# A change to a kernel

A Trainium2 kernel in raw Bass. Each change is traced through the code before it is run; then its result is given, and at the end why.

## The inputs

From the reference program:

~~~python
kernel_name = 'mk_adaln_attn_ffn_d1_seqx_r8_3a2bba'
~~~

The reference program's inputs, by name, type and shape:

~~~text
x: float32 [4, 256, 256]
fside_BxSxS_0: float32 [4, 256, 256]
cond_512: float32 [4, 64]
L0_cond_w: float32 [256]
L0_cond_u: float32 [256]
L0_attn_key: float32 [2, 256, 256]
L0_attn_value: float32 [2, 256, 256]
L0_attn_Wqkv: float32 [768, 256]
L0_attn_bqkv: float32 [768]
L0_attn_Wproj: float32 [256, 256]
L0_attn_bproj: float32 [256]
L0_cond2_w: float32 [256]
L0_cond2_u: float32 [256]
L0_ffn_gate_w: float32 [64, 256]
L0_ffn_gate_bias: float32 [64]
L0_ffn_w1: float32 [64, 64, 256]
L0_ffn_w2: float32 [64, 256, 64]
L0_ffn_shared_up: float32 [256, 256]
L0_ffn_shared_down: float32 [256, 256]
~~~

## The kernel

This version passes the check below. Parts that the changes do not touch are left out, as marked.

~~~python
from contextlib import ExitStack
import concourse.bass as bass
from concourse import mybir
P = 128
B, S, C = 4, 256, 256
TOK = B * S
KC = C // P
H, HD = 16, 16
HB = H // KC
QT = S // P
E, I = 64, 64
G, GT, TOPK = 8, 4, 6
EG = E // G
# ... lines 14 to 19 stand in the diff
MAXROW = 96
# ... lines 21 to 26 stand in the diff
F32 = mybir.dt.float32
F32R = mybir.dt.float32r
I32 = mybir.dt.int32
ALU = mybir.AluOpType
ACT = mybir.ActivationFunctionType
AX_X = mybir.AxisListType.X
V_W1, V_U1, V_W2, V_U2, V_BQ, V_BK, V_BP = (KC * n for n in range(7))
# ... lines 34 to 39 stand in the diff
        def sem(name):
            return ctx.enter_context(nc.semaphore(name))
        ps = ctx.enter_context(nc.psum_tensor("ps", [P, 8, 512], F32))
        x_sb = sb("x_sb", [P, KC, TOK])
        f_sb = sb("f_sb", [P, KC, TOK])
        vec = sb("vec", [P, NVEC])
        cond_sb = sb("cond_sb", [P, B, TD])
        wi = sb("wi", [P, KC, 3 * C])
        wo = sb("wo", [P, KC, C])
        gw = sb("gw", [P, KC, E])
# ... lines 50 to 59 stand in the diff
        tf = sb("tf", [P, B])
        thalf = sb("thalf", [P, B])
# ... lines 62 to 65 left out
        clip = sb("clip", [P, 4, KC, S])
        gkv = clip[:, 0:2]
        ex = sb("ex", [P, 4, KC, S])
# ... lines 69 to 74 left out
        den2 = sb("den2", [P, 3, KC, S])
        hid1 = sb("hid1", [P, KC, S])
        qk_hi = sb("qk_hi", [P, 2, KC, S], F32R)
        qk_lo = sb("qk_lo", [P, 2, KC, S], F32R)
        v_aug = sb("v_aug", [P, 2, QT, H, 32])
        fill = sb("fill", [P, S])
        q_st = sb("q_st", [P, SLOTS, HB, S], F32R)
        k_st = sb("k_st", [P, SLOTS, HB, S], F32R)
# ... lines 83 to 91 left out
        ex2 = sb("ex2", [P, KC, S])
        hid2 = sb("hid2", [P, KC, S])
        hid_hi = sb("hid_hi", [P, KC, TOK], F32R)
        hid_lo = sb("hid_lo", [P, KC, TOK], F32R)
# ... lines 96 to 113 left out
        masked = sb("masked", [P, QT, E + 2])
        etop = sb("etop", [P, QT, 8])
        erep = sb("erep", [P, QT, E + 2])
        wsel = sb("wsel", [P, QT, E])
        wsum = sb("wsum", [P, QT])
# ... lines 119 to 132 stand in the diff
        ld_vec, ld_w, ld_gate = sem("ld_vec"), sem("ld_w"), sem("ld_gate")
        fill_ready, ld_fill = sem("fill_ready"), sem("ld_fill")
# ... lines 135 to 143 stand in the diff
        ln1_ready, lnsum1_ready, rec1_ready, hid1_ready = sem("ln1_ready"), sem("lnsum1_ready"), sem("rec1_ready"), sem("hid1_ready")
        misc_full = [sem(f"misc_full{i}") for i in range(2)]
        misc_free = [sem(f"misc_free{i}") for i in range(2)]
        qk_hi_ready, qk_lo_ready, v_ready = sem("qk_hi_ready"), sem("qk_lo_ready"), sem("v_ready")
        s_ready, max_ready, nmax_hi_ready, nmax_lo_ready = sem("s_ready"), sem("max_ready"), sem("nmax_hi_ready"), sem("nmax_lo_ready")
        t_ready, prob_ready, pv_ready, o_raw_ready = sem("t_ready"), sem("prob_ready"), sem("pv_ready"), sem("o_raw_ready")
# ... lines 150 to 158 stand in the diff
            return (KC * b + half) % SLOTS
        def turn(b, half):
            return (KC * b + half) // SLOTS + 1
        def bank_s(n):
            return ps[:, n % 2, :].rearrange("p (t k) -> p t k", t=QT)
        def bank_t(n):
            return ps[:, 2 + n % 2, :].rearrange("p (t q) -> p t q", t=QT)
# ... lines 166 to 168 left out
        for b in range(B):
            nxt, last = b + 1 < B, b > 0
# ... lines 171 to 182 left out
        def job_bank(job):
            return ps[:, 6 + job_no[job] % 2, :]
# ... lines 185 to 190 left out
        def job_wait(eng, job):
            n = job_no[job]
# ... lines 193 to 202 stand in the diff
            return slice(b * S, (b + 1) * S)
        block = ctx.enter_context(nc.Block())
        @block.sync
        def _(sp):
            sp.dma_start(vec[:], vecs).then_inc(ld_vec, 16)
            sp.dma_start(cond_sb[:], cond.partition_broadcast(P)).then_inc(ld_vec, 16)
            for b in range(B):
                sp.dma_start(f_sb[:, :, tok(b)], fT[:, :, tok(b)]).then_inc(ld_f[b], 16)
                sp.dma_start(x_sb[:, :, tok(b)], xT[:, :, tok(b)]).then_inc(ld_x[b], 16)
                if b == 0:
                    sp.dma_start(wi[:], w_in).then_inc(ld_w, 16)
                    sp.dma_start(bvb[:], bv.partition_broadcast(P)).then_inc(ld_w, 16)
                    sp.dma_start(wo[:], w_out).then_inc(ld_w, 16)
                    sp.wait_ge(fill_ready, 2)
                    for st, r0, r1 in ((q_st, STACK, MAXROW), (k_st, STACK, MAXROW), (k_st, MAXROW, MAXROW + 2)):
                        sp.dma_start(st[r0:r1].rearrange("p n h s -> p (n h) s").bitcast(F32),
# ... lines 219 to 224 stand in the diff
                        sp.wait_ge(ready, 4 * b + 2 * w + 2)
                        sp.dma_start(qk_dram[w, b, :, n].rearrange("t d (h s) -> (d h) t s", s=S),
                                     part[:, w].bitcast(F32)).then_inc(st_qk[w], 16)
            def load_stack(w, b, half):
                n = slot(b, half)
                sp.wait_ge(st_qk[w], 32 * (b + 1))
                if turn(b, half) > 1:
                    sp.wait_ge(t_ready, HB * (KC * b + half - SLOTS + 1))
# ... lines 233 to 240 left out
            def load_rows(b, half):
                for n, (src, ready) in enumerate(((nmax_hi, nmax_hi_ready), (nmax_lo, nmax_lo_ready))):
                    sp.wait_ge(ready, KC * b + half + 1)
                    dst = q_st[MAXROW + n:MAXROW + n + 1, slot(b, half)]
                    sp.dma_start(dst.rearrange("p h (t q) -> p (h t) q", t=QT).bitcast(F32),
                                 src[:, half, :].bitcast(F32)).then_inc(ld_rows[slot(b, half)], 16)
# ... lines 247 to 250 left out
            for b in range(B):
# ... lines 252 to 255 left out
                        load_stack(w, b + 1, 0)
# ... lines 257 to 273 stand in the diff
                    sp.dma_start(out[:, oc, half * HT:(half + 1) * HT], res[:, oc, half, :]).then_inc(st_out, 16)
            sp.wait_ge(st_out, 16 * 2 * KC)
        @block.gpsimd
        def _(pool):
            g = nc.gpsimd
            g.memset(ident[:], 0.0).then_inc(pool_const, 1)
# ... lines 280 to 290 stand in the diff
                pool.wait_ge(ex_ready, 4 * b + 3)
                if b > 0:
                    pool.wait_ge(bwd_ready, 8 * b)
                g.tensor_tensor(ekv[:], ex[:, 0], f, ALU.mult).then_inc(pool_pre, 1)
                for n in range(2):
                    g.tensor_tensor(gk[:, n], gk[:, n], ex[:, 0], ALU.subtract).then_inc(pool_pre, 1)
                for n in range(2):
                    pool.wait_ge(pool_pre, 5 * b + 2 + n)
                    g.tensor_tensor(gkv[:, n], gk[:, n], f, ALU.mult).then_inc(pool_pre, 1)
# ... lines 300 to 325 left out
            for b in range(B):
# ... lines 327 to 333 left out
                if b > 0:
# ... lines 335 to 359 stand in the diff
            a.preload_act_table_set("natural_log_exp_and_others")
# ... lines 361 to 412 left out
            def evacuate_o_ch(b):
                job_wait(sc, ("oc", b))
                if b > 0:
                    n = job_no[("proj", b - 1)]
                    sc.wait_ge(misc_full[n % 2], n // 2 + 1)
                a.activation(o_ch[:], job_bank(("oc", b)).rearrange("p (t q) -> p t q", t=KC), ACT.Copy).then_inc(o_ch_ready, 1)
                sc.wait_ge(o_ch_ready, b + 1)
                sc.sem_inc(job_free(("oc", b)), 1)
            def second_exp(b):
                sc.wait_ge(clip2_ready, b + 1)
                a.activation(ex2[:], ex2[:], ACT.Exp, scale=-1.0).then_inc(ex2_ready, 1)
                sc.wait_ge(den_ready, 2 * b + 2)
                a.activation(den2[:, b % 3], den2[:, b % 3], ACT.Ln).then_inc(lne2_ready, 1)
                sc.wait_ge(ex2_ready, b + 1)
                a.activation(ex2[:], ex2[:], ACT.Ln, bias=1.0).then_inc(lne2_ready, 1)
            def second_rec(b):
                sc.wait_ge(lnsum2_ready, b + 1)
                a.activation(den2[:, b % 3], den2[:, b % 3], ACT.Exp, scale=-1.0).then_inc(rec2_ready, 1)
            def round_hidden(b):
                sc.wait_ge(hid2_ready, b + 1)
                a.activation(hid_hi[:, :, tok(b)], hid2[:], ACT.Copy).then_inc(hid_hi_ready, 1)
# ... lines 434 to 464 stand in the diff
            exponentials(1)
# ... lines 466 to 470 left out
            for b in range(B):
# ... lines 472 to 484 left out
                if b > 0:
                    evacuate_o_ch(b - 1)
# ... lines 487 to 494 stand in the diff
                if b > 0:
                    second_rec(b - 1)
# ... lines 497 to 500 left out
                if b > 0:
# ... lines 502 to 513 stand in the diff
                if b > 1:
                    evacuate_w(b - 2)
                if b + 3 < B:
                    exponentials(b + 3)
# ... lines 518 to 566 stand in the diff
            TT = v.tensor_tensor
            v.memset(fill[0:MAXROW], 0.0).then_inc(fill_ready, 1)
            v.memset(fill[MAXROW:P], 1.0).then_inc(fill_ready, 1)
# ... lines 570 to 577 stand in the diff
                    dve.wait_ge(ex_ready, 4 * b)
                    dve.wait_ge(esum_ready, 4 * b)
                f = f_sb[:, :, tok(b)]
                v.tensor_scalar(clip[:, 0], f, 30.0, None, ALU.min).then_inc(clip_ready, 1)
                for n, u in enumerate((V_U1, V_U2)):
                    for c in range(KC):
                        v.tensor_scalar(clip[:, 1 + n, c], f[:, c], vec[:, u + c:u + c + 1], 30.0,
                                        ALU.add, ALU.min).then_inc(clip_ready, 1)
                dve.wait_ge(ld_x[b], 16)
                v.tensor_scalar(clip[:, 3], x_sb[:, :, tok(b)], -41.0, None, ALU.max).then_inc(clip_ready, 1)
# ... lines 588 to 682 left out
            def normalise(b):
                for qt in range(QT):
                    job = ("ot", b, qt)
                    job_wait(dve, job)
                    src = job_bank(job).rearrange("p (h c) -> p h c", c=32)
                    if b > 0 and qt == 0:
                        n = job_no[("oc", b - 1)]
                        dve.wait_ge(misc_full[n % 2], n // 2 + 1)
                    v.reciprocal(rsum[:, qt], src[:, :, HD]).then_inc(rsum_ready, 1)
                    dve.wait_ge(rsum_ready, QT * b + qt + 1)
                    TT(o_tok[:, qt], src[:, :, 0:HD], rsum[:, qt].unsqueeze(2).broadcast_to([P, H, HD]),
                       ALU.mult).then_inc(o_tok_ready, 1)
                    dve.wait_ge(o_tok_ready, QT * b + qt + 1)
                    dve.sem_inc(job_free(job), 1)
            def residual(b):
                job = ("proj", b)
                job_wait(dve, job)
                for c in range(KC):
                    v.scalar_tensor_tensor(x1[:, c, tok(b)], job_bank(job)[:, c * S:(c + 1) * S],
                                           vec[:, V_BP + c:V_BP + c + 1], x_sb[:, c, tok(b)], ALU.add,
                                           ALU.add).then_inc(x1_ready, 1)
                dve.wait_ge(x1_ready, KC * (b + 1))
                dve.sem_inc(job_free(job), 1)
                if b > 0:
                    dve.wait_ge(lnsum2_ready, b)
                v.tensor_scalar(ex2[:], x1[:, :, tok(b)], -41.0, None, ALU.max).then_inc(clip2_ready, 1)
            def hidden2(b):
                dve.wait_ge(rec2_ready, b + 1)
                dve.wait_ge(numden_ready, 4 * b + 4)
                if b > 0:
                    dve.wait_ge(hid_hi_ready, b)
                    dve.wait_ge(hid_lo_ready, b)
                    n = job_no[("gate", b - 1)]
                    dve.wait_ge(misc_full[n % 2], n // 2 + 1)
                v.scalar_tensor_tensor(hid2[:], num2[:, b % 3], cfac[:, b:b + 1], den2[:, b % 3], ALU.mult,
                                       ALU.mult).then_inc(hid2_ready, 1)
            def router(b):
                count = [b * ROUTE_STEPS]
                def step(ins):
                    ins.then_inc(route, 1)
                    count[0] += 1
                def settled():
                    dve.wait_ge(route, count[0])
# ... lines 726 to 790 left out
                settled()
                step(v.tensor_reduce(wsum[:], wsel[:], AX_X, ALU.add))
                yield
                settled()
                step(v.tensor_scalar(wsum1[:], wsum[:], 1e-20, None, ALU.add))
                yield
                settled()
# ... lines 798 to 822 stand in the diff
            first_sums(1)
# ... lines 824 to 840 left out
            route_last = iter(())
            for b in range(B):
# ... lines 843 to 875 left out
                next(route_last, None)
                if b > 0:
                    residual(b - 1)
                if nxt2:
                    scans(b + 2, 0, 6, 8)
                if nxt:
# ... lines 882 to 890 stand in the diff
                    scans(b + 2, 1, 0, 6)
                if b > 0:
                    hidden2(b - 1)
# ... lines 894 to 896 left out
                    num_den(b + 2, 0)
# ... lines 898 to 966 stand in the diff
            def project(b, name):
# ... lines 968 to 970 left out
                w = "qkv".index(name) * C
                for t in range(KC):
                    for c in range(KC):
# ... lines 974 to 976 left out
                        last = mm(job_bank(job)[:, t * S:(t + 1) * S], weights, tokens, start=(c == 0),
                                  stop=(c == KC - 1))
                last.then_inc(job_sem(job), 1)
            def scores(b, h):
# ... lines 981 to 985 left out
                for qt in range(QT):
                    last = mm(bank_s(n)[:, qt], q_st[0:MAXROW, slot(b, h // HB), h % HB, qt * P:(qt + 1) * P],
# ... lines 988 to 1026 left out
            def turn_normalised(b):
# ... lines 1028 to 1030 left out
                for c in range(KC):
                    for qt in range(QT):
                        last = nc.tensor.transpose(job_bank(job)[:, c * S + qt * P:c * S + (qt + 1) * P],
                                                   o_tok[:, qt, c * HB:(c + 1) * HB].rearrange("p h d -> p (h d)"), ident[:])
                last.then_inc(job_sem(job), 1)
            def project_out(b):
                job = ("proj", b)
                job_begin(pe, job)
                pe.wait_ge(o_ch_ready, b + 1)
                for t in range(KC):
                    for c in range(KC):
                        last = mm(job_bank(job)[:, t * S:(t + 1) * S], wo[:, c, t * P:(t + 1) * P], o_ch[:, c, :],
                                  start=(c == 0), stop=(c == KC - 1))
                last.then_inc(job_sem(job), 1)
            def gate(b):
                job = ("gate", b)
                job_begin(pe, job)
                pe.wait_ge(ld_gate, 32)
                pe.wait_ge(hid2_ready, b + 1)
                for t in range(QT):
                    for c in range(KC):
                        last = mm(job_bank(job)[:, t * E:(t + 1) * E], hid2[:, c, t * P:(t + 1) * P], gw[:, c, :],
                                  start=(c == 0), stop=(c == KC - 1))
                last.then_inc(job_sem(job), 1)
# ... lines 1055 to 1063 stand in the diff
                project(0, name)
            pe.wait_ge(ident_ready, 1)
            pe.wait_ge(dve_const, 1)
            pe.wait_ge(ld_fill, 48)
            def second_half(b):
# ... lines 1069 to 1078 left out
                    values(b - 1, 2)
                scores(b, HB + 2)
# ... lines 1081 to 1114 stand in the diff
                second_half(b)
                if b + 1 < B:
# ... lines 1117 to 1141 left out
                if b + 1 < B:
# ... lines 1143 to 1153 stand in the diff
                    gate(b - 1)
                values(b, 1)
                if b > 1:
                    turn_weights(b - 2)
            for h in range(HB + 2, H):
# ... lines 1159 to 1215 stand in the diff
    from concourse.bass_utils import run_bass_kernel_spmd
# ... lines 1217 to 1221 left out
    wqkv = arr("L0_attn_Wqkv").reshape(KC, HB, 3, HD, C)
# ... lines 1223 to 1225 left out
    cols = [arr("L0_cond_w"), arr("L0_cond_u"), arr("L0_cond2_w"), arr("L0_cond2_u"), bqkv[0], bqkv[1],
            arr("L0_attn_bproj")]
    up = np.concatenate([arr("L0_ffn_shared_up"), arr("L0_ffn_w1").reshape(E * I, C)])
    down = np.concatenate([arr("L0_ffn_shared_down").T, arr("L0_ffn_w2").transpose(0, 2, 1).reshape(E * I, C)])
    up = up.reshape(NT, P, KC, P).transpose(0, 3, 2, 1).reshape(NT, P, C)
# ... lines 1231 to 1240 left out
        "tiles": np.concatenate([up, down.reshape(NT, P, C)], axis=2),
# ... lines 1242 to 1250 left out
~~~

## The check

Each version is built for the chip and then run in the instruction-level simulator with its race detector on. The run must end, and the outputs must be finite and agree with the reference within bounds. A version can fail by a data race, a semaphore race, a deadlock, NaN or inf, wrong values, a read of memory that it has not written, or a refusal by the build. The simulator fills memory that was never written with NaN and refuses most reads of bytes that still belong to an earlier tile. The race detector takes semaphore waits and drains, with what follows from them, as order. Queue order serves between TensorE's matmuls and transposes, except in the row-tile case below; on another engine it does not order a compute instruction's write after an earlier compute instruction's read, whatever the distance. It also counts as data races, when nothing orders them, two engines on one PSUM bank and 32-partition quadrant, reads included; two matmuls from different row tiles of one tiling mode into one bank and quadrant; and two Pool instructions in which different Q7 cores both read or both write the same 16 partitions, the cores being counted from each operand's start partition. A wait on an engine's compute instruction covers its earlier compute instructions. Most reads of SBUF or PSUM bytes last written under another tensor's name are refused, padding included.

## Change 1, to the kernel above

~~~diff
--- before.py
+++ after.py
@@ -14,6 +14,8 @@
 TILES = E * I // P
 SHARED = 256 // P
 NT = TILES + SHARED
+UNITS = 2 * NT
+HEAD = 18
 TD = 64
 ROLE = 4
 STACK = ROLE * HD
@@ -21,6 +23,7 @@
 HT = 512
 SCALE = float(HD) ** 0.5
 SLOTS = 3
+RING = 4
 PRING = 8
 BIG = 1.0e30
 NONE = -3.0e38
@@ -34,6 +37,7 @@
 NVEC = 7 * KC
 def bass_adaln_attn_ffn(nc, xT, fT, cond, vecs, w_in, w_out, gate_w, bv, gate_bias, tiles, out):
     qk_dram = nc.dram_tensor("qk_split", (2, B, KC, 2, HD, HB * S), F32, kind="Internal").ap()
+    gates = nc.dram_tensor("gates", (NT, 2, TOK), F32, kind="Internal").ap()
     with ExitStack() as ctx:
         def sb(name, shape, dt=F32):
             return ctx.enter_context(nc.sbuf_tensor(name, shape, dt))
@@ -50,10 +54,7 @@
         bvb = sb("bvb", [P, C])
         gbb = sb("gbb", [P, E])
         ident = sb("ident", [P, P])
-        selval = sb("selval", [P, P])
-        sel_i = sb("sel_i", [P, P], I32)
-        tile_i = sb("tile_i", [P, TILES], I32)
-        tile_no = sb("tile_no", [P, TILES])
+        unity = sb("unity", [2 * SHARED, TOK])
         tsum = sb("tsum", [P, B])
         tex = sb("tex", [P, B])
         tden = sb("tden", [P, B])
@@ -119,14 +120,13 @@
         wsum1 = sb("wsum1", [P, QT])
         wrec = sb("wrec", [P, QT])
         wful = sb("wful", [P, QT, E])
-        wsplit = sb("wsplit", [P, QT, 2 * E])
-        w_ch = sb("w_ch", [P, TOK], F32R)
-        raw = clip[:, 0:2].rearrange("p k c s -> p k (c s)")
-        t_hi = k_st[:, 2, 0:4].rearrange("p (k n) s -> p k (n s)", k=2)
-        t_lo = k_st[:, 2, 4:8].rearrange("p (k n) s -> p k (n s)", k=2)
-        sel = k_st[:, 0, 0].rearrange("p (k m) -> p k m", k=2)
+        w_ch = sb("w_ch", [E, TOK])
+        raw = clip[:].rearrange("p k c s -> p k (c s)")
+        spread = ex[:].rearrange("p k c s -> p k (c s)")
+        t_hi = k_st[:, 2].rearrange("p (k n) s -> p k (n s)", k=RING)
+        t_lo = q_st[:, 2].rearrange("p (k n) s -> p k (n s)", k=RING)
         relu, sq, act = (scan[:, 2 * n:2 * n + 2].rearrange("p k c s -> p k (c s)") for n in range(3))
-        act_hi, act_lo = (q_st[:, 2, 4 * n:4 * n + 4].rearrange("p (k n) s -> p k (n s)", k=2) for n in range(2))
+        act_hi, act_lo = (x[:].rearrange("p k c s -> p k (c s)") for x in (qk_hi, qk_lo))
         res = f_sb[:].rearrange("p c (k s) -> p c k s", k=2)
         ld_f = [sem(f"ld_f{b}") for b in range(B)]
         ld_x = [sem(f"ld_x{b}") for b in range(B)]
@@ -135,9 +135,11 @@
         st_qk = [sem(f"st_qk{w}") for w in range(2)]
         ld_stack = [sem(f"ld_stack{n}") for n in range(SLOTS)]
         ld_rows = [sem(f"ld_rows{n}") for n in range(SLOTS)]
-        ld_raw = [sem(f"ld_raw{i}") for i in range(2)]
+        ld_raw = [sem(f"ld_raw{i}") for i in range(RING)]
+        ld_spread = [sem(f"ld_spread{i}") for i in range(RING)]
+        unity_ready, st_unity, st_gates = sem("unity_ready"), sem("st_unity"), sem("st_gates")
         st_out = sem("st_out")
-        pool_const, dve_const, ident_ready, tile_no_ready = sem("pool_const"), sem("dve_const"), sem("ident_ready"), sem("tile_no_ready")
+        pool_const, dve_const, ident_ready = sem("pool_const"), sem("dve_const"), sem("ident_ready")
         tsum_ready, setup_exp, setup_step, decay_ready = sem("tsum_ready"), sem("setup_exp"), sem("setup_step"), sem("decay_ready")
         clip_ready, ex_ready, pool_pre, esum_ready = sem("clip_ready"), sem("ex_ready"), sem("pool_pre"), sem("esum_ready")
         fwd_ready, bwd_ready, numden_ready, den_ready = sem("fwd_ready"), sem("bwd_ready"), sem("numden_ready"), sem("den_ready")
@@ -150,9 +152,8 @@
         rsum_ready, o_tok_ready, o_ch_ready, x1_ready = sem("rsum_ready"), sem("o_tok_ready"), sem("o_ch_ready"), sem("x1_ready")
         clip2_ready, ex2_ready, lne2_ready, lnsum2_ready, rec2_ready = sem("clip2_ready"), sem("ex2_ready"), sem("lne2_ready"), sem("lnsum2_ready"), sem("rec2_ready")
         hid2_ready, hid_hi_ready, hid_lo_ready = sem("hid2_ready"), sem("hid_hi_ready"), sem("hid_lo_ready")
-        gex_ready, route, wsplit_ready, w_ch_ready = sem("gex_ready"), sem("route"), sem("wsplit_ready"), sem("w_ch_ready")
-        up_hi_ready, up_lo_ready, dn_hi_ready, dn_lo_ready = sem("up_hi_ready"), sem("up_lo_ready"), sem("dn_hi_ready"), sem("dn_lo_ready")
-        sel_ready, h_ready, wb_ready, relu_ready = sem("sel_ready"), sem("h_ready"), sem("wb_ready"), sem("relu_ready")
+        gex_ready, route, wful_ready, w_ch_ready = sem("gex_ready"), sem("route"), sem("wful_ready"), sem("w_ch_ready")
+        t_hi_ready, t_lo_ready, h_ready, relu_ready = sem("t_hi_ready"), sem("t_lo_ready"), sem("h_ready"), sem("relu_ready")
         sq_ready, act_ready, act_hi_ready, act_lo_ready = sem("sq_ready"), sem("act_ready"), sem("act_hi_ready"), sem("act_lo_ready")
         down_done, res_ready = sem("down_done"), sem("res_ready")
         def slot(b, half):
@@ -193,10 +194,8 @@
             eng.wait_ge(misc_full[n % 2], n // 2 + 1)
         def job_free(job):
             return misc_free[job_no[job] % 2]
-        def bank_h(half):
-            return ps[:, half, :]
-        def bank_w(half):
-            return ps[:, 6 + half, :]
+        def bank_h(k):
+            return ps[:, k, :]
         def bank_acc(oc, half):
             return ps[:, 2 + 2 * oc + half, :]
         def tok(b):
@@ -219,6 +218,23 @@
                                      fill[r0:r1].unsqueeze(1).broadcast_to([r1 - r0, SLOTS * HB, S])).then_inc(ld_fill, 16)
             sp.dma_start(gw[:], gate_w).then_inc(ld_gate, 16)
             sp.dma_start(gbb[:], gate_bias.partition_broadcast(P)).then_inc(ld_gate, 16)
+            sp.wait_ge(unity_ready, 1)
+            sp.dma_start(gates[0:SHARED].rearrange("t r s -> (t r) s"), unity[:]).then_inc(st_unity, 16)
+            def load_raw(t, k):
+                sp.dma_start(raw[:, k], tiles[t]).then_inc(ld_raw[k], 16)
+            def load_spread(half, t, k):
+                for r in range(2):
+                    sp.dma_start(spread[r * (P // 2):(r + 1) * (P // 2), k],
+                                 gates[t, r, half * HT:(half + 1) * HT].unsqueeze(0).broadcast_to([P // 2, HT])
+                                 ).then_inc(ld_spread[k], 16)
+            def store_gates(b):
+                sp.wait_ge(w_ch_ready, b + 1)
+                sp.dma_start(gates[SHARED:NT, :, tok(b)].rearrange("t r s -> (t r) s"), w_ch[:, tok(b)]).then_inc(st_gates, 16)
+            def load_unit(n, half, t, k):
+                sp.wait_ge(t_lo_ready, n - RING + 1)
+                load_raw(t, k)
+                sp.wait_ge(act_ready, n - RING + 1)
+                load_spread(half, t, k)
             def store_qk(b):
                 for w in range(2):
                     for n, (part, ready) in enumerate(((qk_hi, qk_hi_ready), (qk_lo, qk_lo_ready))):
@@ -257,17 +273,34 @@
                 if b + 1 == B:
                     sp.wait_ge(ex_ready, 4 * B)
                     sp.wait_ge(esum_ready, 4 * B)
-                    for i in range(2):
-                        sp.dma_start(raw[:, i, :], tiles[i]).then_inc(ld_raw[i], 16)
+                    for n in range(RING):
+                        load_raw(n, n)
                 load_rows(b, 1)
                 if b + 1 < B:
                     for w in range(2):
                         load_stack(w, b + 1, 1)
-            with sp.Fori(0, NT // 2 - 1) as i:
-                for k in range(2):
-                    sp.wait_ge(dn_hi_ready, 2 * i + k + 1)
-                    sp.wait_ge(dn_lo_ready, 2 * i + k + 1)
-                    sp.dma_start(raw[:, k, :], tiles[2 * i + k + 2]).then_inc(ld_raw[k], 16)
+            sp.wait_ge(st_unity, 16)
+            sp.wait_ge(lnsum1_ready, B)
+            sp.wait_ge(bwd_ready, 8 * B)
+            store_gates(0)
+            store_gates(1)
+            sp.wait_ge(st_gates, 32)
+            for n in range(RING):
+                load_spread(0, n, n)
+            store_gates(2)
+            for n in range(RING, HEAD + RING):
+                load_unit(n, 0, n, n % RING)
+            store_gates(3)
+            with sp.Fori(0, (NT - HEAD - RING) // RING) as i:
+                for k in range(RING):
+                    n = RING * i + HEAD + RING + k
+                    load_unit(n, 0, n, (HEAD + k) % RING)
+            sp.wait_ge(st_gates, 64)
+            with sp.Fori(0, NT // RING) as i:
+                for k in range(RING):
+                    load_unit(RING * i + NT + k, 1, RING * i + k, (NT + k) % RING)
+            for n in range(UNITS - NT % RING, UNITS):
+                load_unit(n, 1, n - NT, n % RING)
             for half in range(2):
                 for oc in range(KC):
                     sp.wait_ge(res_ready, 2 * half + oc + 1)
@@ -280,11 +313,7 @@
             pool.wait_ge(pool_const, 1)
             g.affine_select(out=ident[:], in_=ident[:], compare_op=ALU.not_equal, fill=1.0, base=0,
                             pattern=[[-1, P]], channel_multiplier=1).then_inc(ident_ready, 1)
-            g.iota(sel_i[:], pattern=[[-1, 2], [0, E]], base=0, channel_multiplier=1).then_inc(pool_const, 1)
-            g.iota(tile_i[:], pattern=[[2, TILES]], base=0, channel_multiplier=0).then_inc(pool_const, 1)
-            pool.wait_ge(pool_const, 3)
-            g.tensor_copy(selval[:], sel_i[:]).then_inc(pool_const, 1)
-            g.tensor_copy(tile_no[:], tile_i[:]).then_inc(tile_no_ready, 1)
+            g.memset(unity[:], 1.0).then_inc(unity_ready, 1)
             def products(b):
                 f = f_sb[:, :, tok(b)]
                 pool.wait_ge(ld_f[b], 16)
@@ -335,25 +364,15 @@
                     split_hidden(b - 1)
                 if b + 2 < B:
                     add_logs1(b + 2)
-            def square(n, half):
+            def square(n, k):
                 pool.wait_ge(relu_ready, n + 1)
-                g.tensor_tensor(sq[:, half], relu[:, half], relu[:, half], ALU.mult).then_inc(sq_ready, 1)
-            for n in range(2 * SHARED):
-                k = n % SHARED
-                if n >= SHARED:
-                    pool.wait_ge(act_hi_ready, n - 1)
-                    pool.wait_ge(act_lo_ready, n - 1)
-                square(n, k)
-                pool.wait_ge(act_hi_ready, n + 1)
-                g.tensor_tensor(act_lo[:, k], sq[:, k], act_hi[:, k].bitcast(F32), ALU.subtract).then_inc(act_lo_ready, 1)
-            for half in range(2):
-                pool.wait_ge(act_lo_ready, 2 * (SHARED - 1) + half + 1)
-                pool.wait_ge(act_hi_ready, 2 * (SHARED - 1) + half + 1)
-                square(2 * SHARED + half, half)
-            with pool.Fori(1, TILES) as t:
-                for half in range(2):
-                    pool.wait_ge(act_ready, 2 * (t - 1) + half + 1)
-                    square(2 * (t + SHARED) + half, half)
+                g.tensor_tensor(sq[:, k], relu[:, k], relu[:, k], ALU.mult).then_inc(sq_ready, 1)
+            square(0, 0)
+            square(1, 1)
+            with pool.Fori(1, NT) as i:
+                for k in range(2):
+                    pool.wait_ge(act_ready, 2 * i + k - 1)
+                    square(2 * i + k, k)
         @block.scalar
         def _(sc):
             a = nc.scalar
@@ -434,31 +453,30 @@
             def gate_exp(b):
                 job = ("gate", b)
                 job_wait(sc, job)
-                if b > 0:
-                    sc.wait_ge(wsplit_ready, 2 * b)
                 a.activation(gex[:], job_bank(job)[:, 0:QT * E].rearrange("p (t e) -> p t e", t=QT), ACT.Exp,
                              scale=-1.0).then_inc(gex_ready, 1)
                 sc.wait_ge(gex_ready, b + 1)
                 sc.sem_inc(job_free(job), 1)
             def evacuate_w(b):
                 job_wait(sc, ("wt", b))
-                a.activation(w_ch[:, tok(b)], job_bank(("wt", b))[:, 0:S], ACT.Copy).then_inc(w_ch_ready, 1)
+                a.activation(w_ch[:, tok(b)], job_bank(("wt", b))[0:E, 0:S], ACT.Copy).then_inc(w_ch_ready, 1)
                 sc.wait_ge(w_ch_ready, b + 1)
                 sc.sem_inc(job_free(("wt", b)), 1)
-            def split_up(k):
-                sc.wait_ge(ld_raw[k], 16)
-                a.activation(t_hi[:, k, 0:C], raw[:, k, 0:C], ACT.Copy).then_inc(up_hi_ready, 1)
-            def split_down(k):
-                a.activation(t_hi[:, k, C:2 * C], raw[:, k, C:2 * C], ACT.Copy).then_inc(dn_hi_ready, 1)
-            def rectify(n, half):
+            def split_hi(n, k, turns):
+                sc.wait_ge(ld_raw[k], 16 * turns)
+                if not isinstance(n, int) or n >= RING:
+                    sc.wait_ge(down_done, n - RING + 1)
+                a.activation(t_hi[:, k], raw[:, k], ACT.Copy).then_inc(t_hi_ready, 1)
+            def rectify(n, k):
                 sc.wait_ge(h_ready, n + 1)
-                a.activation(relu[:, half], bank_h(half), ACT.Relu).then_inc(relu_ready, 1)
-            def round_act(n, half):
-                sc.wait_ge(act_ready, n - 2 * SHARED + 1)
-                a.activation(act_hi[:, half], act[:, half], ACT.Copy).then_inc(act_hi_ready, 1)
-            def round_shared(n, half):
-                sc.wait_ge(sq_ready, n + 1)
-                a.activation(act_hi[:, half], sq[:, half], ACT.Copy).then_inc(act_hi_ready, 1)
+                if not isinstance(n, int) or n >= 2:
+                    sc.wait_ge(sq_ready, n - 1)
+                a.activation(relu[:, k], bank_h(k), ACT.Relu).then_inc(relu_ready, 1)
+            def round_act(n, k):
+                sc.wait_ge(act_ready, n + 1)
+                if not isinstance(n, int) or n >= 2:
+                    sc.wait_ge(down_done, n - 1)
+                a.activation(act_hi[:, k], act[:, k], ACT.Copy).then_inc(act_hi_ready, 1)
             exponentials(0)
             log_den(0)
             reciprocal1(0)
@@ -487,8 +505,8 @@
                 probabilities(b, 2, 6)
                 negate_max(b, 1)
                 if b + 1 == B:
-                    split_up(0)
-                    split_up(1)
+                    split_hi(0, 0, 1)
+                    split_hi(1, 1, 1)
                 if b > 0:
                     second_exp(b - 1)
                 probabilities(b, 6, 7)
@@ -502,12 +520,8 @@
                     round_hidden(b - 1)
                 if b + 1 == B:
                     probabilities(b, HB, HB + 2)
-                if b + 1 == B:
-                    rectify(0, 0)
                 if b > 0:
                     gate_exp(b - 1)
-                if b + 1 == B:
-                    rectify(1, 1)
                 if b + 2 < B:
                     reciprocal1(b + 2)
                 evacuate_o(b, 1)
@@ -518,49 +532,36 @@
             probabilities(B - 1, HB + 2, HB + 4)
             probabilities(B - 1, HB + 4, H)
             evacuate_o(B - 1, 2)
-            split_down(0)
             evacuate_o(B - 1, 3)
-            round_shared(0, 0)
-            split_down(1)
-            round_shared(1, 1)
-            evacuate_o_ch(B - 1)
-            evacuate_w(B - 2)
-            second_exp(B - 1)
-            second_rec(B - 1)
-            round_hidden(B - 1)
-            gate_exp(B - 1)
-            for k in range(2):
-                sc.wait_ge(sq_ready, k + 1)
-                rectify(2 + k, k)
-                sc.wait_ge(ld_raw[k], 32)
-                a.activation(t_hi[:, k, 0:C], raw[:, k, 0:C], ACT.Copy).then_inc(up_hi_ready, 1)
-            for k in range(2):
-                sc.wait_ge(down_done, k + 1)
-                round_shared(2 + k, k)
-            evacuate_w(B - 1)
-            def tile(t, k, split=True, up_wait=None):
-                if split:
-                    sc.wait_ge(ld_raw[1 - k], up_wait)
-                    sc.wait_ge(h_ready, 2 * t)
-                    a.activation(t_hi[:, 1 - k, 0:C], raw[:, 1 - k, 0:C], ACT.Copy).then_inc(up_hi_ready, 1)
-                if isinstance(t, int) and t == SHARED:
-                    sc.wait_ge(down_done, 2 * SHARED - 1)
-                else:
-                    sc.wait_ge(down_done, 2 * (t - 1))
-                split_down(k)
-                for half in range(2):
-                    sc.wait_ge(sq_ready, 2 * (t - 1) + half + 1)
-                    rectify(2 * t + half, half)
-                for half in range(2):
-                    sc.wait_ge(down_done, 2 * (t - 1) + half + 1)
-                    round_act(2 * t + half, half)
-            tile(2, 0, split=False)
-            tile(3, 1, up_wait=48)
-            with sc.Fori(2, NT // 2 - 1) as i:
-                tile(2 * i, 0, up_wait=16 * i + 16)
-                tile(2 * i + 1, 1, up_wait=16 * i + 32)
-            tile(NT - 2, 0, up_wait=16 * (NT // 2))
-            tile(NT - 1, 1, split=False)
+            for n in range(HEAD):
+                rectify(n, n % 2)
+                if n == 1:
+                    evacuate_o_ch(B - 1)
+                if n == 3:
+                    second_exp(B - 1)
+                if n == 4:
+                    second_rec(B - 1)
+                if n == 5:
+                    round_hidden(B - 1)
+                if n == 6:
+                    gate_exp(B - 1)
+                if n > 0:
+                    round_act(n - 1, (n - 1) % 2)
+                split_hi(n + 2, (n + 2) % RING, (n + 2) // RING + 1)
+                if n == 3:
+                    evacuate_w(B - 2)
+                if n == 14:
+                    evacuate_w(B - 1)
+            with sc.Fori(0, (UNITS - 2 - HEAD) // RING) as i:
+                for k in range(RING):
+                    n = RING * i + HEAD + k
+                    rectify(n, k % 2)
+                    round_act(n - 1, (k + 1) % 2)
+                    split_hi(n + 2, (HEAD + k + 2) % RING, i + (HEAD + k + 2) // RING + 1)
+            for n in range(UNITS - 2, UNITS):
+                rectify(n, n % 2)
+                round_act(n - 1, (n - 1) % 2)
+            round_act(UNITS - 1, 1)
         @block.vector
         def _(dve):
             v = nc.vector
@@ -570,8 +571,6 @@
             v.memset(v_aug[:, :, :, :, HD:32], 1.0).then_inc(dve_const, 1)
             v.memset(gsum[:, :, G:G + 4], NONE).then_inc(dve_const, 1)
             v.memset(masked[:, :, E:E + 2], NONE).then_inc(dve_const, 1)
-            dve.wait_ge(pool_const, 4)
-            v.tensor_scalar(selval[E:P, :], selval[E:P, :], float(-E), None, ALU.add).then_inc(dve_const, 1)
             def clips(b):
                 dve.wait_ge(ld_f[b], 16)
                 if b > 0:
@@ -798,25 +797,17 @@
                 step(v.reciprocal(wrec[:], wsum1[:]))
                 yield
                 settled()
-                for t in range(QT):
-                    step(v.tensor_scalar(wful[:, t], wsel[:, t], wrec[:, t:t + 1], 2.5, ALU.mult, ALU.mult))
-                yield
-                assert count[0] == (b + 1) * ROUTE_STEPS, count[0]
-                settled()
                 if b > 0:
                     n = job_no[("wt", b - 1)]
                     dve.wait_ge(misc_full[n % 2], n // 2 + 1)
-                v.tensor_copy(wsplit[:, :, 0:E].bitcast(F32R), wful[:]).then_inc(wsplit_ready, 1)
-                yield
-                dve.wait_ge(wsplit_ready, 2 * b + 1)
-                TT(wsplit[:, :, E:2 * E].bitcast(F32R), wful[:], wsplit[:, :, 0:E], ALU.subtract).then_inc(wsplit_ready, 1)
-                yield
-            ROUTE_STEPS = 34
-            def split_up(k):
-                TT(t_lo[:, k, 0:C], raw[:, k, 0:C], t_hi[:, k, 0:C].bitcast(F32), ALU.subtract).then_inc(up_lo_ready, 1)
-            def split_down(k):
-                TT(t_lo[:, k, C:2 * C], raw[:, k, C:2 * C], t_hi[:, k, C:2 * C].bitcast(F32),
-                   ALU.subtract).then_inc(dn_lo_ready, 1)
+                for t in range(QT):
+                    v.tensor_scalar(wful[:, t], wsel[:, t], wrec[:, t:t + 1], 2.5, ALU.mult, ALU.mult).then_inc(wful_ready, 1)
+                yield
+                assert count[0] == (b + 1) * ROUTE_STEPS, count[0]
+            ROUTE_STEPS = 32
+            def split_lo(n, k):
+                dve.wait_ge(t_hi_ready, n + 1)
+                TT(t_lo[:, k], raw[:, k], t_hi[:, k].bitcast(F32), ALU.subtract).then_inc(t_lo_ready, 1)
             scans(0, 0, 0, 4)
             scans(0, 1, 0, 4)
             scans(0, 0, 4, 8)
@@ -882,9 +873,8 @@
                     add_v_bias(b + 1)
                 low_max(b, 1)
                 if b + 1 == B:
-                    for k in range(2):
-                        dve.wait_ge(up_hi_ready, k + 1)
-                        split_up(k)
+                    for n in range(2):
+                        split_lo(n, n)
                 for _ in route_last:
                     pass
                 if nxt2:
@@ -898,69 +888,64 @@
                 if b + 3 < B:
                     clips(b + 3)
                 route_last = router(b - 1) if b > 0 else iter(())
-            def select(t, k):
-                v.tensor_scalar(sel[:, k], selval[:], tile_no[:, bass.ds(t, 1)], None, ALU.is_equal).then_inc(sel_ready, 1)
-            for _ in route_last:
-                pass
-            dve.wait_ge(dn_hi_ready, 1)
-            split_down(0)
-            normalise(B - 1)
-            dve.wait_ge(dn_hi_ready, 2)
-            split_down(1)
-            residual(B - 1)
-            dve.wait_ge(lne2_ready, 2 * B)
-            TT(den2[:, (B - 1) % 3], den2[:, (B - 1) % 3], ex2[:], ALU.add).then_inc(lnsum2_ready, 1)
-            hidden2(B - 1)
-            dve.wait_ge(hid_hi_ready, B)
-            TT(hid_lo[:, :, tok(B - 1)], hid2[:], hid_hi[:, :, tok(B - 1)].bitcast(F32),
-               ALU.subtract).then_inc(hid_lo_ready, 1)
-            def gated(n, half):
+            def gated(n, k, s, turns):
                 dve.wait_ge(sq_ready, n + 1)
-                dve.wait_ge(wb_ready, n - 2 * SHARED + 1)
-                dve.wait_ge(act_lo_ready, n - 1)
-                TT(act[:, half], sq[:, half], bank_w(half), ALU.mult).then_inc(act_ready, 1)
-            def low_act(n, half):
+                dve.wait_ge(ld_spread[s], 32 * turns)
+                if not isinstance(n, int) or n >= 2:
+                    dve.wait_ge(act_hi_ready, n - 1)
+                    dve.wait_ge(act_lo_ready, n - 1)
+                TT(act[:, k], sq[:, k], spread[:, s], ALU.mult).then_inc(act_ready, 1)
+            def low_act(n, k):
                 dve.wait_ge(act_hi_ready, n + 1)
-                TT(act_lo[:, half], act[:, half], act_hi[:, half].bitcast(F32), ALU.subtract).then_inc(act_lo_ready, 1)
-            dve.wait_ge(tile_no_ready, 1)
-            dve.wait_ge(dve_const, 4)
-            route_last = router(B - 1)
-            for n in range(5):
-                next(route_last, None)
-            dve.wait_ge(up_hi_ready, 3)
-            split_up(0)
-            for _ in route_last:
-                pass
-            select(0, 0)
-            dve.wait_ge(up_hi_ready, 4)
-            split_up(1)
-            def tile(t, k, split=True, pick=True):
-                if split:
-                    dve.wait_ge(up_hi_ready, t + 2)
-                    split_up(1 - k)
-                if pick:
-                    if not isinstance(t, int) or t > SHARED:
-                        dve.wait_ge(wb_ready, 2 * (t - SHARED))
-                    select(t - SHARED + 1, 1 - k)
-                dve.wait_ge(dn_hi_ready, t + 1)
-                split_down(k)
-                for half in range(2):
-                    gated(2 * t + half, half)
-                for half in range(2):
-                    dve.wait_ge(down_done, 2 * (t - 1) + half + 1)
-                    low_act(2 * t + half, half)
-            tile(2, 0, split=False)
-            tile(3, 1)
-            with dve.Fori(2, NT // 2 - 1) as i:
-                tile(2 * i, 0)
-                tile(2 * i + 1, 1)
-            tile(NT - 2, 0)
-            tile(NT - 1, 1, split=False, pick=False)
-            for half in range(2):
-                dve.wait_ge(down_done, 2 * NT - 1 + half)
+                TT(act_lo[:, k], act[:, k], act_hi[:, k].bitcast(F32), ALU.subtract).then_inc(act_lo_ready, 1)
+            def result(half):
+                dve.wait_ge(down_done, (half + 1) * NT)
                 for oc in range(KC):
                     TT(res[:, oc, half], bank_acc(oc, half), x1[:, oc, half * HT:(half + 1) * HT],
                        ALU.add).then_inc(res_ready, 1)
+            for _ in route_last:
+                pass
+            normalise(B - 1)
+            route_last = router(B - 1)
+            for n in range(HEAD):
+                if n > 0:
+                    low_act(n - 1, (n - 1) % 2)
+                gated(n, n % 2, n % RING, n // RING + 1)
+                split_lo(n + 2, (n + 2) % RING)
+                if n == 1:
+                    residual(B - 1)
+                if n == 3:
+                    dve.wait_ge(lne2_ready, 2 * B)
+                    TT(den2[:, (B - 1) % 3], den2[:, (B - 1) % 3], ex2[:], ALU.add).then_inc(lnsum2_ready, 1)
+                if n == 4:
+                    hidden2(B - 1)
+                if n == 5:
+                    dve.wait_ge(hid_hi_ready, B)
+                    TT(hid_lo[:, :, tok(B - 1)], hid2[:], hid_hi[:, :, tok(B - 1)].bitcast(F32),
+                       ALU.subtract).then_inc(hid_lo_ready, 1)
+                if n >= 6:
+                    for _ in range(3):
+                        next(route_last, None)
+            assert next(route_last, None) is None
+            def loop(first, units):
+                with dve.Fori(0, units // RING) as i:
+                    for k in range(RING):
+                        n = RING * i + first + k
+                        low_act(n - 1, (first + k + 1) % 2)
+                        gated(n, (first + k) % 2, (first + k) % RING, i + (first + k) // RING + 1)
+                        split_lo(n + 2, (first + k + 2) % RING)
+            loop(HEAD, NT - HEAD)
+            for n in range(NT, NT + RING):
+                low_act(n - 1, (n - 1) % 2)
+                gated(n, n % 2, n % RING, n // RING + 1)
+                split_lo(n + 2, (n + 2) % RING)
+            result(0)
+            loop(NT + RING, NT - RING - 2)
+            for n in range(UNITS - 2, UNITS):
+                low_act(n - 1, (n - 1) % 2)
+                gated(n, n % 2, n % RING, n // RING + 1)
+            low_act(UNITS - 1, 1)
+            result(1)
         @block.tensor
         def _(pe):
             mm = nc.tensor.matmul
@@ -1055,9 +1040,9 @@
             def turn_weights(b):
                 job = ("wt", b)
                 job_begin(pe, job)
-                pe.wait_ge(wsplit_ready, 2 * (b + 1))
+                pe.wait_ge(wful_ready, 2 * (b + 1))
                 for t in range(QT):
-                    last = nc.tensor.transpose(job_bank(job)[:, t * P:(t + 1) * P], wsplit[:, t], ident[:])
+                    last = nc.tensor.transpose(job_bank(job)[0:E, t * P:(t + 1) * P], wful[:, t], ident[:])
                 last.then_inc(job_sem(job), 1)
             pe.wait_ge(ld_w, 48)
             for name in "qkv":
@@ -1081,34 +1066,26 @@
                 scores(b, HB + 3)
                 if b > 0:
                     values(b - 1, 3)
-            def up(k, half, slot, parts=(0, 1)):
-                cols = slice(parts[0] * S, (parts[-1] + 1) * S)
+            def up(n, half, k, s):
+                pe.wait_ge(t_lo_ready, n + 1)
+                if not isinstance(n, int) or n >= 2:
+                    pe.wait_ge(relu_ready, n - 1)
                 for c in range(KC):
-                    w_hi, w_lo = (w[:, k, c * P:(c + 1) * P] for w in (t_hi, t_lo))
-                    x_hi, x_lo = (x[:, c, half * HT:(half + 1) * HT][:, cols] for x in (hid_hi, hid_lo))
-                    mm(bank_h(slot)[:, cols], w_hi, x_hi, start=(c == 0), stop=False)
-                    mm(bank_h(slot)[:, cols], w_hi, x_lo, start=False, stop=False)
-                    last = mm(bank_h(slot)[:, cols], w_lo, x_hi, start=False, stop=(c == KC - 1))
-                if parts[-1] == 1:
-                    last.then_inc(h_ready, 1)
-            def shared_up(n, parts=(0, 1)):
-                if parts[0] == 0:
-                    pe.wait_ge(up_lo_ready, n % 2 + 1)
-                    if n >= 2:
-                        pe.wait_ge(relu_ready, n - 1)
-                up(n % 2, n // 2, n % 2, parts)
-            def down(k, half, slot, first=False, final=False):
+                    w_hi, w_lo = (w[:, s, c * P:(c + 1) * P] for w in (t_hi, t_lo))
+                    x_hi, x_lo = (x[:, c, half * HT:(half + 1) * HT] for x in (hid_hi, hid_lo))
+                    mm(bank_h(k), w_hi, x_hi, start=(c == 0), stop=False)
+                    mm(bank_h(k), w_hi, x_lo, start=False, stop=False)
+                    last = mm(bank_h(k), w_lo, x_hi, start=False, stop=(c == KC - 1))
+                last.then_inc(h_ready, 1)
+            def down(n, half, k, s, first=False, final=False):
+                pe.wait_ge(act_lo_ready, n + 1)
                 for oc in range(KC):
-                    w_hi, w_lo = (w[:, k, C + oc * P:C + (oc + 1) * P] for w in (t_hi, t_lo))
+                    w_hi, w_lo = (w[:, s, C + oc * P:C + (oc + 1) * P] for w in (t_hi, t_lo))
                     acc = bank_acc(oc, half)
-                    mm(acc, w_hi, act_hi[:, slot], start=first, stop=False, skip_group_check=True)
-                    mm(acc, w_hi, act_lo[:, slot], start=False, stop=False, skip_group_check=True)
-                    last = mm(acc, w_lo, act_hi[:, slot], start=False, stop=final, skip_group_check=True)
+                    mm(acc, w_hi, act_hi[:, k], start=first, stop=False, skip_group_check=True)
+                    mm(acc, w_hi, act_lo[:, k], start=False, stop=False, skip_group_check=True)
+                    last = mm(acc, w_lo, act_hi[:, k], start=False, stop=final, skip_group_check=True)
                 last.then_inc(down_done, 1)
-            def shared_down(n):
-                pe.wait_ge(dn_lo_ready, n % 2 + 1)
-                pe.wait_ge(act_lo_ready, n + 1)
-                down(n % 2, n // 2, n % 2, first=(n % 2 == 0))
             scores(0, 0)
             scores(0, 1)
             for b in range(B):
@@ -1143,11 +1120,6 @@
                     scores(b + 1, 0)
                     scores(b + 1, 1)
                 else:
-                    pe.wait_ge(hid_lo_ready, 2)
-                    pe.wait_ge(hid_hi_ready, 2)
-                    pe.wait_ge(max_ready, H * B)
-                    shared_up(0)
-                    shared_up(1)
                     shifted_scores(b, HB)
                     shifted_scores(b, HB + 1)
                 if b > 0:
@@ -1159,57 +1131,43 @@
                 shifted_scores(B - 1, h)
             values(B - 1, 2)
             values(B - 1, 3)
+            pe.wait_ge(hid_lo_ready, 2)
+            pe.wait_ge(hid_hi_ready, 2)
+            pe.wait_ge(max_ready, H * B)
+            up(0, 0, 0, 0)
             turn_out(B - 1)
-            shared_down(0)
+            up(1, 0, 1, 1)
             turn_normalised(B - 1)
-            project_out(B - 1)
-            turn_weights(B - 2)
-            shared_down(1)
-            def spread(k, half):
-                mm(bank_w(half), sel[:, k], w_ch[:, half * HT:(half + 1) * HT], start=True,
-                   stop=True).then_inc(wb_ready, 1)
-            def step(t, k):
-                pe.wait_ge(up_lo_ready, t + 1)
-                for half in range(2):
-                    pe.wait_ge(relu_ready, 2 * (t - 1) + half + 1)
-                    up(k, half, half)
-                    if half == 0:
-                        pe.wait_ge(sel_ready, t - SHARED + 1)
-                    pe.wait_ge(act_ready, 2 * (t - SHARED - 1) + half + 1)
-                    spread(k, half)
-                pe.wait_ge(dn_lo_ready, t)
-                for half in range(2):
-                    pe.wait_ge(act_lo_ready, 2 * (t - 1) + half + 1)
-                    down(1 - k, half, half)
-            pe.wait_ge(hid_lo_ready, B - 1)
-            pe.wait_ge(hid_hi_ready, B - 1)
-            shared_up(2, (0,))
-            shared_up(3, (0,))
-            gate(B - 1)
+            for n in range(2, HEAD):
+                up(n, 0, n % 2, n % RING)
+                if n == 2:
+                    project_out(B - 1)
+                    turn_weights(B - 2)
+                if n == 6:
+                    gate(B - 1)
+                if n == 14:
+                    turn_weights(B - 1)
+                down(n - 2, 0, n % 2, (n - 2) % RING, first=(n == 2))
+            with pe.Fori(0, (NT - HEAD) // RING) as i:
+                for k in range(RING):
+                    n = RING * i + HEAD + k
+                    up(n, 0, k % 2, (HEAD + k) % RING)
+                    down(n - 2, 0, k % 2, (HEAD + k - 2) % RING)
             pe.wait_ge(hid_lo_ready, B)
             pe.wait_ge(hid_hi_ready, B)
-            shared_up(2, (1,))
-            shared_up(3, (1,))
-            pe.wait_ge(up_lo_ready, SHARED + 1)
-            pe.wait_ge(relu_ready, 3)
-            up(0, 0, 0)
-            shared_down(2)
-            pe.wait_ge(relu_ready, 4)
-            up(0, 1, 1)
-            turn_weights(B - 1)
-            shared_down(3)
-            pe.wait_ge(w_ch_ready, B)
-            pe.wait_ge(sel_ready, 1)
-            for half in range(2):
-                spread(0, half)
-            step(3, 1)
-            with pe.Fori(2, NT // 2) as i:
-                step(2 * i, 0)
-                step(2 * i + 1, 1)
-            pe.wait_ge(dn_lo_ready, NT)
-            for half in range(2):
-                pe.wait_ge(act_lo_ready, 2 * (NT - 1) + half + 1)
-                down(1, half, half, final=True)
+            for n in range(NT, NT + 2):
+                up(n, 1, n % 2, n % RING)
+                down(n - 2, 0, n % 2, (n - 2) % RING, final=(n == NT + 1))
+            for n in range(NT + 2, NT + 2 + RING):
+                up(n, 1, n % 2, n % RING)
+                down(n - 2, 1, n % 2, (n - 2) % RING, first=(n == NT + 2))
+            with pe.Fori(0, (NT - 2 - RING) // RING) as i:
+                for k in range(RING):
+                    n = RING * i + NT + 2 + RING + k
+                    up(n, 1, k % 2, (NT + 2 + k) % RING)
+                    down(n - 2, 1, k % 2, (NT + k) % RING)
+            for n in range(UNITS - 2, UNITS):
+                down(n, 1, n % 2, n % RING, final=(n == UNITS - 1))
 def kernel(**inputs):
     import numpy as np
     import concourse.bacc as bacc
~~~

### Trace

1. Hunks in order.
   - Constants UNITS = 2*34 = 68, HEAD = 18, RING = 4 (TILES = 32, SHARED = 2, NT = 34).
   - New DRAM tensor `gates` (34, 2, 1024).
   - `selval`, `sel_i`, `tile_i`, `tile_no`, `wsplit` go. `unity` [4, 1024] comes, and `w_ch` becomes [64, 1024] F32.
   - `raw` now covers all of `clip`, `spread` aliases `ex`, `t_hi`/`t_lo` alias slot 2 of `k_st`/`q_st`, `act_hi`/`act_lo` alias `qk_hi`/`qk_lo`.
   - Semaphores: `ld_raw` and `ld_spread` get four each. `unity_ready`, `st_unity`, `st_gates`, `wful_ready`, `t_hi_ready`, `t_lo_ready` are new.
   - `bank_w` goes and `bank_h(k)` uses banks 0 and 1.
   - Sync: gate stores, spread loads and a ring of unit loads.
   - Pool: `unity` memset and a squares loop.
   - Scalar: `split_hi`, `rectify`, `round_act`, an unrolled head of 18 units and a loop.
   - Vector: router ends at `wful`; `split_lo`, `gated`, `low_act`, `result`.
   - Tensor: `turn_weights` over `wful`, `up`/`down` per unit, halves in sequence.

2. Ring indices on sync. Raw units 0..3 are loaded in the last batch.
   - The unrolled units are 4..21. Then `(NT - HEAD - RING) // RING` = 3 trips give 22..33 with slots 2,3,0,1; 22 % 4 = 2 agrees.
   - The second half has 8 trips, units 34..65 with tiles 0..31 and first slot 34 % 4 = 2. The tail is units 66, 67 with tiles 32, 33.
   - All 68 units are covered once.

3. Gate layout. `gates[SHARED:NT, :, tok(b)]` has 32*2 = 64 rows, equal to `w_ch`'s 64 partitions. `unity` has 4 rows for two shared tiles. `spread` puts row r on 64 partitions, and I = 64, so each expert's half tile gets its own gate. Half 0 is tokens 0..511, batches 0 and 1. `sp.wait_ge(st_gates, 32)` comes after exactly two stores, with the third not yet issued, so 32 means both landed, by the Trainium skill's "DMA: Bandwidth & Descriptors" page: only the full count shows landing.

4. Slot reuse. Does a new raw tile overwrite one still being read? `load_unit` has `sp.wait_ge(t_lo_ready, n - RING + 1)`; for n = 4 that is 1, and `split_lo(0)` itself waited on `t_hi_ready` 1, so both readers are done. The spread load waits `act_ready` 1, which is `gated(0)` finished. In a middle trip, n = 40, both waits ask 37. Closed. `split_hi(n)` waits `down_done` n - 3, so the tile in that slot has been consumed.

5. Turn counts. `split_hi(4, 0, 4 // 4 + 1)` waits `ld_raw[0]` >= 32, so it needs the second load of slot 0, which is unit 4. In the Fori, k = 0, n = 18: `split_hi(20, 0, i + 5 + 1)` asks for 96, six loads (units 0,4,...,20). Consistent.

6. Is the second load of slot 0 issued before the scalar queue needs it? The sync queue reads, in order: `for n in range(RING): load_spread(0, n, n)`, then `store_gates(2)`, then `for n in range(RING, HEAD + RING): load_unit(...)`. `store_gates(2)` begins with `sp.wait_ge(w_ch_ready, b + 1)`, here 3. No other printed line loads raw unit 4, so `ld_raw[0]` stays at 16 until `w_ch_ready` reaches 3.

7. Who takes `w_ch_ready` to 3? Only `evacuate_w` increments it, by one per call.
   - In the batch loop, `if b > 1: evacuate_w(b - 2)` gives batches 0 and 1 (b = 2, 3), so the value is 2 on leaving.
   - Batches 2 and 3 were formerly called after the loop; the removed lines show `evacuate_w(B - 2)` and `evacuate_w(B - 1)` there. Now they sit in the head at `if n == 3` and `if n == 14`.

8. The head on the scalar engine, trip by trip.
   - n = 0: `rectify(0)`, `split_hi(2, 2, 1)`, threshold 16 met.
   - n = 1: `rectify(1)`, `evacuate_o_ch(3)`, `round_act(0)`, `split_hi(3, 3, 1)`, met.
   - n = 2: `rectify(2)`, `round_act(1)`, `split_hi(4, 0, 2)`: `sc.wait_ge(ld_raw[0], 32)`.
   - n = 3: `rectify(3)`, `second_exp(3)`, `round_act(2)`, `split_hi(5, 1, 2)`, and only then `evacuate_w(2)`.
   So the third `w_ch_ready` increment stands behind `split_hi(4)` and `split_hi(5)` on one queue.

9. Can the circle open elsewhere? Scalar waits at n = 2 for `ld_raw[0]` 32. Sync stands in `store_gates(2)` waiting for `w_ch_ready` 3. That increment is later on the scalar queue. A wait stops the instructions behind it on that queue; the Trainium skill's PSUM page calls the ScalarE queue strict FIFO. The other engines cannot help: Vector stops at `split_lo(4)` on `t_hi_ready` 5, and PE's `turn_weights(2)` fills the job bank, which nobody evacuates. The cycle has no timing in it, so it holds on every schedule that gets that far.

10. Remaining places. `store_gates(3)` after unit 21's load needs `evacuate_w(3)` at n = 14, whose earlier splits use units up to 16: no circle there. The final downs number 68: 2..17, the 16 of the loop, the two at NT, then half 1; `result(0)` waits 34, `result(1)` 68. The router step count is 34 - 2 = 32 after the two `wful` steps leave `route`. `t_hi` on slot 2 starts after idx 5 (batch 2, half 1) was its last user, since 6 % 3 = 0 and 7 % 3 = 1. The new transposes read fp32 [128, 64] and write 64 partitions, and `evacuate_w` reads `[0:E, 0:S]`, which matches. Space changes by about +1.8 KiB net (4096 added, some 2.3 KiB removed); the total cannot be formed from the printed lines.

11. Weighing. Nothing on the printed lines shows a race or a refused operand ahead of the stop. The `ex`/`spread` aliasing rests on waits `lnsum1_ready` B and `bwd_ready` 8B, whose readers are partly left out. The certain fault is the circle of steps 6 to 9: sync holds unit 4's raw load behind the batch-2 gate store, and the scalar engine holds that batch's evacuation behind unit 4's split. The forecast is a hang in the head of the expert phase.

Verdict before the run: it deadlocks (chance of passing: 3 in 100).

### Result

The version deadlocked.

~~~text
DeadlockException: Deadlock detected!
simulate(): machine quiescent with 8 timeline(s) still parked — deadlock:
  Core 0: ACT waits for SP, SP waits for ACT.
  The program has branches, so an instruction said to be still to come may never run.
  Core 0: ACT is stuck at I-1079 (EventSemaphore, just before kernel.py:469): ld_raw0 (Sem121) is 16 and must be >= 32. SP I-212 (DMACopy, kernel.py:224) would add 16, but comes 1 instruction after I-210, where SP is stuck; 6 more instructions would add to it.
  Core 0: SP is stuck at I-210 (DMACopy, kernel.py:232): w_ch_ready (Sem182) is 2 and must be >= 3. ACT I-1097 (Activation, kernel.py:462) would add 1, but comes 11 instructions after I-1079, where ACT is stuck; 1 more instruction would add to it.
  Core 0: PE is stuck at I-3310 (EventSemaphore, just before kernel.py:1076): t_lo_ready (Sem184) is 4 and must be >= 5. DVE I-2068 (TensorTensor, kernel.py:810) would add 1, but DVE is stuck at it; 27 more instructions would add to it.
  Core 0: DVE is stuck at I-2068 (TensorTensor, kernel.py:810): t_hi_ready (Sem183) is 4 and must be >= 5. ACT I-1080 (Activation, kernel.py:469) would add 1, but comes 1 instruction after I-1079, where ACT is stuck; 19 more instructions would add to it.
  Core 0: PL is stuck at I-636 (TensorTensor, kernel.py:369): relu_ready (Sem186) is 3 and must be >= 4. ACT I-1083 (Activation, kernel.py:474) would add 1, but comes 3 instructions after I-1079, where ACT is stuck; 20 more instructions would add to it.
~~~

## Trying a fix

Steps 6 to 9 found this circle. ACT, in `split_hi(4, 0, 2)`, has `ld_raw0` at 16 and needs 32; SP, in `store_gates(2)`, has `w_ch_ready` at 2 and needs 3. PE, DVE and PL follow ACT. A repair must run `evacuate_w(B - 2)` before that split.

~~~diff
--- before.py
+++ after.py
@@ -548,7 +548,7 @@
                 if n > 0:
                     round_act(n - 1, (n - 1) % 2)
+                if n == 2:
+                    evacuate_w(B - 2)
                 split_hi(n + 2, (n + 2) % RING, (n + 2) // RING + 1)
-                if n == 3:
-                    evacuate_w(B - 2)
                 if n == 14:
                     evacuate_w(B - 1)
~~~

PE stood in `up(4)`, so it had passed `turn_weights(B - 2)` with ACT no further than `round_act(1)`; the earlier evacuation can therefore finish. It releases `store_gates(2)`, then unit 4's load. The remaining risk is hidden: `turn_weights(B - 1)` before `down(12)` needs the router to reach `wful` within 24 steps, since `split_hi(16)` waits for that down, and its yields are partly left out. Races in the expert phase are also untested. A pass is more likely than not. Chance of passing: 76 in 100.

The patched version passed the check.

The run confirms that `evacuate_w(B - 2)` can finish before `split_hi(4, 0, 2)` and that nothing else stops the check; the patched version was not run on a chip. The patch cures the circle and keeps the whole change. ACT's split of unit 4 stands behind PE's `turn_weights(B - 2)`, as it did before through its wait for `down_done`. The try's "must" is too strong: by the printed lines, moving `store_gates(2)` behind the load of unit 5 on SP would open the circle as well. The forecast's remark on router yields rested partly on left-out lines.

## Why change 1 failed

The rule is that a blocked wait holds everything behind it on its own queue, as the message shows for both ACT and SP; the Trainium skill's PSUM page states strict FIFO for ScalarE. Before the change SP had no gate store, so no wait for `w_ch_ready` stood ahead of its raw loads: PE read `w_ch` directly.

A chip would hang too, since neither wait depends on timing.

The trace in hindsight. The forecast was right. Steps 6 to 8 decided it, and they hold. Step 9's picture of the other engines also holds.

Two places rested on left-out lines: the space total in step 10 and the readers of `ex` in step 11. The patched version keeps both and passes, so neither blocks the check. Step 10's clearance of `store_gates(3)` is likewise borne out, since that call stays after unit 21.

To carry over. When a change puts a wait on a queue, such as that of a store among ring loads, find the instruction that satisfies the wait. Check that nothing which must come before that instruction, on its own queue or through another engine's waits, needs anything placed behind the new wait.
